# A change to a kernel

A Trainium2 kernel in raw Bass. Each change is traced through the code before it is run; then its result is given, and at the end why.

## The inputs

From the reference program:

~~~python
kernel_name = 'mk_macaron_d1_jaxref_r8_69a2a2'
_drawn_inputs = setup_inputs
def setup_inputs(seed: int=0):
    np.random.seed(seed)
    _w = jnp.asarray
    def _L0_attn_setup():
        import jax, jax.numpy as jnp
        import numpy as np
        COSINE_SIM_SCALE = 8.0
        LN_EPS = 1e-05
        HEADS = 8
        def _l2norm(t, eps=1e-12):
            return t * jax.lax.rsqrt(jnp.sum(t * t, axis=-1, keepdims=True) + eps)
        key = jax.random.key(seed)
        k1, k2, k3 = jax.random.split(key, 3)
        b, n, dim = (2, 256, 128)
        inner = 64
        return {'x': jax.random.normal(k1, (b, n, dim), dtype=jnp.float32), 'ln_w': jnp.ones((dim,), dtype=jnp.float32), 'ln_b': jnp.zeros((dim,), dtype=jnp.float32), 'w_qkv': jax.random.normal(k2, (dim, 3 * inner), dtype=jnp.float32) * 0.02, 'w_out': jax.random.normal(k3, (inner, dim), dtype=jnp.float32) * 0.02}
    _L0_attn_in = _L0_attn_setup()
    def _L0_ffn_setup():
        import jax, jax.numpy as jnp
        import numpy as np
        TEMPERATURE = 0.5
        CAPACITY_FACTOR = 1.25
        TOP_K = 1
        key = jax.random.key(seed)
        ks = jax.random.split(key, 5)
        B, S, D, H, E = (4, 256, 128, 256, 8)
        s = 0.02
        return {'x': jax.random.normal(ks[0], (B, S, D), jnp.float32), 'gate_w': jax.random.normal(ks[1], (E, D), jnp.float32) * s, 'gate_b': jnp.zeros((E,), jnp.float32), 'rms_w': jnp.ones((E,), jnp.float32), 'w1': jax.random.normal(ks[2], (E, D, H), jnp.float32) * s, 'b1': jnp.zeros((E, H), jnp.float32), 'w2': jax.random.normal(ks[3], (E, H, D), jnp.float32) * s, 'b2': jnp.zeros((E, D), jnp.float32)}
    _L0_ffn_in = _L0_ffn_setup()
    _d = {'L0_attn_x': _L0_attn_in['x'], 'L0_attn_ln_w': _L0_attn_in['ln_w'], 'L0_attn_ln_b': _L0_attn_in['ln_b'], 'L0_attn_w_qkv': _L0_attn_in['w_qkv'], 'L0_attn_w_out': _L0_attn_in['w_out'], 'L0_ffn_gate_w': _L0_ffn_in['gate_w'], 'L0_ffn_gate_b': _L0_ffn_in['gate_b'], 'L0_ffn_rms_w': _L0_ffn_in['rms_w'], 'L0_ffn_w1': _L0_ffn_in['w1'], 'L0_ffn_b1': _L0_ffn_in['b1'], 'L0_ffn_w2': _L0_ffn_in['w2'], 'L0_ffn_b2': _L0_ffn_in['b2']}
    _x0 = _d['L0_attn_x']
    _d['L0_attn_x'] = jax.random.normal(jax.random.fold_in(jax.random.key(seed), 1), (2, 1024, 128), dtype=_x0.dtype)
    del _x0
    return _d
def setup_inputs(seed=0):
    import zlib
    import numpy as np
    out = dict(_drawn_inputs(seed))
    spreads = {'L0_attn_ln_w': (1.0, 0.6),
     'L0_attn_ln_b': (0.0, 0.8),
     'L0_ffn_gate_b': (0.0, 0.8),
     'L0_ffn_rms_w': (1.0, 0.6),
     'L0_ffn_b1': (0.0, 0.1),
     'L0_ffn_b2': (0.0, 0.1)}
    factors = {'L0_attn_w_qkv': 4.813, 'L0_attn_w_out': 4.617, 'L0_ffn_gate_w': 8.0}
    for name, (base, spread) in spreads.items():
        noise = np.random.default_rng([zlib.crc32(name.encode()), seed]).standard_normal(out[name].shape)
        drawn = base * np.exp(spread * noise) if base else spread * noise
        out[name] = jnp.asarray(drawn.astype(out[name].dtype))
    for name, factor in factors.items():
        out[name] = (out[name] * factor).astype(out[name].dtype)
    return out
~~~

## The kernel

This version passes the check below. Parts that the changes do not touch are left out, as marked.

~~~python
from contextlib import ExitStack
import concourse.bass as bass
import numpy as np
from concourse import mybir
from concourse.alu_op_type import AluOpType as ALU
P = 128
BATCH, SEQ, DIM = 2, 1024, 128
TOKENS = BATCH * SEQ
TILES = TOKENS // P
GROUP_TILES = 4
GROUP = GROUP_TILES * P
GROUPS = TOKENS // GROUP
# ... lines 13 to 22 left out
QUADS = 2
ROW = 32
HALF = P // 2
SPREAD = ROW // QUADS
BLOCKS = GROUP // ROW
SCALE = 8.0
# ... lines 29 to 31 left out
S_SETS = 3
CORNER_SLOTS = 4
P_SLOTS = 8
PV_LAG = 3
PV_CLOSER = 35
FFN, ATT = 0, 1
Q_GROUPS = SEQ // GROUP
TURNS = 2 * (GROUPS - 1)
LAST = GROUPS - 1
# ... lines 41 to 65 left out
def score_items(q_group):
    full = [[(kt, 0, GROUP, 0)] for kt in range(GROUP_TILES * q_group)]
    d = GROUP_TILES * q_group
    later = [[(d, 64, 448, 0), (d + 3, 448, 64, 448)], [(d + 1, 192, 320, 0), (d + 2, 320, 192, 320)]]
    corners = [(d + i, P * i, HALF, HALF * (i // 2)) for i in range(GROUP_TILES)]
    return full + later + [corners]
def build(nc, x, ln_w, ln_b, w_qkv, w_out, gate_w, gate_b, rms_w, w1, b1, w2, b2, out):
# ... lines 73 to 79 left out
    with ctx:
        def sb(name, shape, dt=f32):
            return ctx.enter_context(nc.sbuf_tensor(name, shape, dt))
        def sem(name):
            return ctx.enter_context(nc.semaphore(name))
# ... lines 85 to 136 left out
        probs = sb("probs", [P, P_SLOTS, 2, GROUP])
# ... lines 138 to 142 left out
        turned_dram = [nc.dram_tensor(f"turned{n}", (P, GROUP), f32, kind="Internal").ap() for n in range(TURNS)]
        ps = ctx.enter_context(nc.psum_tensor("ps", [P, 8, GROUP], f32))
        x_in = [sem(f"x_in{g}") for g in range(GROUPS)]
        small_in, b2_in, rows_in, wqkv_in, wout_in = (sem(n) for n in ("small_in", "b2_in", "rows_in", "wqkv_in", "wout_in"))
        w1_in = [sem(f"w1_in{k}") for k in range(WEIGHT_PARTS)]
        w2_in = [sem(f"w2_in{k}") for k in range(WEIGHT_PARTS)]
        out_stored = sem("out_stored")
        const_self, const_ready = sem("const_self"), sem("const_ready")
        small_t, cols_ready = sem("small_t"), sem("cols_ready")
        first_half_t, first_half_hi = sem("first_half_t"), sem("first_half_hi")
        x_in_first, var_first, rstd_first = sem("x_in_first"), sem("var_first"), sem("rstd_first")
        w1_hi_ready, w1_ready = sem("w1_hi_ready"), sem("w1_ready")
        w2_hi_ready, w2_ready = sem("w2_hi_ready"), sem("w2_ready")
        bn_done, mv_done, var_done, rstd_done, xn_done, ln_t, xf_done = (
            [sem(f"{n}_{kind}") for kind in ("ffn", "att")]
            for n in ("bn_done", "mv_done", "var_done", "rstd_done", "xn_done", "ln_t", "xf_done"))
        hi_done, xT_ready = sem("hi_done"), sem("xT_ready")
        gate_mm, gate_logits_done, gate_self, gate_rms_done, gate_shifted, gate_tanh_done, gate_ready = (
            sem(n) for n in ("gate_mm", "gate_logits_done", "gate_self", "gate_rms_done", "gate_shifted", "gate_tanh_done",
                             "gate_ready"))
        up_done, gelu_done, h_hi_done, split_done, down_done = (
            sem(n) for n in ("up_done", "gelu_done", "h_hi_done", "split_done", "down_done"))
        cols_zero = sem("cols_zero")
        y_evac, y_t, resid = sem("y_evac"), sem("y_t"), sem("resid")
        qkv_mm, qkv_copied, sq_done, seed_done, newton_done, qkn_done, hi16_done, stack_done = (
            sem(n) for n in ("qkv_mm", "qkv_copied", "sq_done", "seed_done", "newton_done", "qkn_done", "hi16_done",
                             "stack_done"))
        stacks_in = [sem(f"stacks_in{p}") for p in range(GROUPS)]
# ... lines 171 to 177 stand in the diff
        job_filled, job_emptied = sem("job_filled"), sem("job_emptied")
        turned, bounced, early_hi = sem("turned"), sem("bounced"), sem("early_hi")
        features_in = {F: sem(f"features_in{F}") for F in range(GROUPS + 1, 2 * GROUPS)}
        y_in = {F: sem(f"y_in{F}") for F in range(GROUPS, 2 * GROUPS - 1)}
        units = [(b, qg, quad) for b in range(BATCH) for qg in range(Q_GROUPS) for quad in range(QUADS)]
        steps = []
        for u, (b, qg, quad) in enumerate(units):
            items = score_items(qg)
            for k, item in enumerate(items):
                for pair in range(2):
                    steps.append(dict(unit=u, b=b, qg=qg, quad=quad, pair=pair, item=item, first=(k == 0),
                                      last=(k == len(items) - 1), local=k, corners=(k == len(items) - 1),
                                      diagonal=any(kt >= GROUP_TILES * qg for kt, *_ in item)))
        masks_until, n_masks = [], 0
        for st in steps:
            n_masks += 2 if st["diagonal"] else 0
            masks_until.append(n_masks)
        quad_steps = len(steps) // 2
        quads_until_unit = [max(i for i, st in enumerate(steps) if st["unit"] == u) // 2 + 1 for u in range(len(units))]
        last_quad = [n - 1 for n in quads_until_unit]
        halves = ((0, 1), (2, 3))
        SEED_OPS = 4
        pairs = len(units) // QUADS
        first_of_pair = [0] + [quads_until_unit[QUADS * i - 1] for i in range(1, pairs)]
        q1, q2, q3 = first_of_pair[1:]
        jobs = [((q1, q1 + 1), "ln", LAST), ((q1 + 4, q1 + 5), "qkv", 0), ((q1 + 6, q1 + 7), "qkv", 1),
                ((q1 + 8, q1 + 9), "project", (0, 0)), ((q1 + 11, q1 + 12), "project", (0, 1)),
                ((q2 + 1, q2 + 3), "project", (1, 0)), ((q2 + 4, q2 + 5), "project", (1, 1)),
                ((q3, q3 + 1), "ffn_ln", 0), ((q3 + 5, q3 + 6), "project", (2, 0)),
                ((q3 + 8, q3 + 9), "project", (2, 1)), ((quad_steps, quad_steps), "project", (pairs - 1, None))]
        job_number = {(kind, arg): n for n, (_, kind, arg) in enumerate(jobs)}
        pieces_at = {quad: (n, piece) for n, (quads, *_) in enumerate(jobs[:-1]) for piece, quad in enumerate(quads)}
        gate_at = {q3 + 4: GROUPS, quad_steps - 3: GROUPS + 1}
        LATER_GATES = {0: GROUPS + 1, 2: GROUPS + 2, 3: GROUPS + 3}
        TANH_AT = 72
        def gate_of(layer, g):
# ... lines 214 to 223 stand in the diff
            at = jobs[n][0][0]
            return 13 - output_bank(steps[2 * min(at, quad_steps - 1)]["unit"] // QUADS)
        def pair_of_job(n):
            return steps[2 * min(jobs[n][0][0], quad_steps - 1)]["unit"] // QUADS
        by_dma = [("features", F) for F in range(GROUPS + 1, 2 * GROUPS)] + [("y", F) for F in range(GROUPS, 2 * GROUPS - 1)]
        turn_number = {what: n for n, what in enumerate(by_dma)}
        ALL_LANDED = 16 * P // ROW
        EARLY = GROUPS, GROUPS + 1
        def landing_slot(n):
            return w_raw[:, GROUP * n:GROUP * n + GROUP]
        def features(F):
            return xf[:, FFN, :] if F <= GROUPS else landing_slot(F - GROUPS - 1)
        def y_rows(F):
            return landing_slot(F - 1)
        def hi_until(F):
            return F + 1 if F < GROUPS else F + 1 - len(EARLY)
        def makes_features(F):
            return F + 1 if F < LAST else F + 2 if F in EARLY else None
        def pv_until(k):
            return k + 1 - (PV_LAG if k < PV_CLOSER else PV_LAG - 1)
        def v_part(quad):
            return slice(SPREAD * quad, SPREAD * quad + HEAD_DIM)
        def v_of(tiles, quad):
            return v_ones[:, tiles, 4 * quad:4 * quad + 4, v_part(quad)]
        def vector_rounds(layer, c, F):
            ends = isinstance(F, int) and F == 2 * GROUPS - 1 and c == CHUNKS - 1
            return c in VECTOR_ROUNDS[layer] and not ends
        def rounded_until(layer, F, c):
            first, second = (len(chunks) for chunks in VECTOR_ROUNDS)
            here = sum(i <= c for i in VECTOR_ROUNDS[layer])
            return first * F + here if layer == 0 else second * F + (first - second) * GROUPS + here
        def ffn_groups(eng, layer, group):
            for g in range(GROUPS):
                group(g)
        def schedule(layer, g):
            if layer == 1:
# ... lines 260 to 266 stand in the diff
        def corner_probs():
            return w_raw[:, V_CORNERS:].rearrange("p (s n h q) -> p s n h q", s=CORNER_SLOTS, n=GROUP_TILES, h=2)
        def corner_slot(unit, pair):
            return (2 * unit + pair) % CORNER_SLOTS
        def v_columns(qkv, quad):
            at = 2 * INNER + INNER // QUADS * quad
            return qkv[:, :, at:at + INNER // QUADS].rearrange("p t (h d) -> p t h d", h=4)
        def zero_fill(eng, tiles, done):
            eng.memset(v_ones[:, tiles, 0:4, HEAD_DIM + 1:ROW], 0.0).then_inc(done, 1)
            eng.memset(v_ones[:, tiles, 4:8, 0:SPREAD], 0.0).then_inc(done, 1)
            eng.memset(v_ones[:, tiles, 4:8, SPREAD + HEAD_DIM + 1:ROW], 0.0).then_inc(done, 1)
        def qkv_banks(p):
            return (BANK_KT, BANK_QT) if p == LAST - 1 else (BANK_QT, BANK_KT)
        def stack_words(stack):
            return stack[:, :, :].rearrange("p h r -> p (h r)").bitcast(f32)
        def newton_steps(p):
            return 3 if p >= LAST - 1 else 4
        def newton_until(p):
            return 3 * sum(newton_steps(i) for i in range(p + 1))
        def inverse_lengths(eng, p, rounds=range(3)):
            eng.wait_ge(seed_done, SEED_OPS * p + SEED_OPS)
            for step in rounds:
                done = newton_until(p - 1) + newton_steps(p) * step
                if done:
                    eng.wait_ge(newton_done, done)
                eng.tensor_tensor(newton[:, :], rnorm[:, :], rnorm[:, :], ALU.mult).then_inc(newton_done, 1)
                eng.wait_ge(newton_done, done + 1)
                eng.tensor_tensor(newton[:, :], newton[:, :], ss[:, :], ALU.mult).then_inc(newton_done, 1)
# ... lines 295 to 334 left out
        def _(sp):
# ... lines 336 to 367 left out
            def bounce(what, dst, done):
# ... lines 369 to 372 left out
                rows = turned_dram[n].rearrange("(u v) (i w z) -> w v i u z", v=ROW, w=P // ROW, z=ROW)
                for w in range(P // ROW):
                    sp.dma_start(dst[ROW * w:ROW * w + ROW, :].rearrange("p (i u z) -> p i u z", i=GROUP_TILES, z=ROW),
                                 rows[w]).then_inc(done, 16)
# ... lines 377 to 380 left out
            for parity, rows in enumerate((bottoms, tops)):
                unused = corner_probs()[rows, :, :, parity, :].rearrange("p s n q -> p (s n) q")
                nothing = o_scaled[rows, 0:2, :].rearrange("p b r -> p (b r)").unsqueeze(1)
                sp.dma_start(unused, nothing.to_broadcast([HALF, CORNER_SLOTS * GROUP_TILES, HALF])).then_inc(corners_zero, 16)
            v_by_parity = v_ones[:, :, :, :].rearrange("p (a b) h r -> p b a (h r)", b=2)
            for p in range(GROUPS):
# ... lines 387 to 390 left out
                for parity, rows in enumerate((tops, bottoms)):
                    sp.dma_start(v_corners()[rows, 2 * p:2 * p + 2, :, :].rearrange("p a h r -> p a (h r)"),
# ... lines 393 to 408 left out
        def _(pe):
            def ln_transpose(kind, n, others):
# ... lines 411 to 413 left out
                for i in range(GROUP_TILES):
                    m = pe.transpose(ps[:, BANK_LN, P * i:P * i + P], xn[:, kind, i, :], ident[:, :])
                m.then_inc(ln_t[kind], 1)
            def first_transposes(half, done):
                for i in halves[half]:
                    pe.wait_ge(xn_done[FFN], i + 1)
                    m = pe.transpose(ps[:, FIRST_BANKS[half], P * i:P * i + P], xn[:, FFN, i, :], ident[:, :])
                m.then_inc(done, 1)
            def gate_product(F, bank=BANK_GATE):
# ... lines 423 to 430 left out
                for strip in range(P // ROW):
                    m = pe.matmul(ps[ROW * strip:ROW * strip + ROW, bank, 0:GROUP_TILES * ROW],
                                  cols[:, COL_GATE:COL_GATE + ROW], tokens[:, strip, :, :], start=True, stop=True)
                m.then_inc(gate_mm, 1)
            def up(layer, F, c, g):
# ... lines 436 to 438 left out
                bank = ps[:, BANK_H + c % RING, :]
# ... lines 440 to 456 left out
            def down(layer, F, c):
                starts = isinstance(F, int) and F == 0 and c % 4 == 0
                w = slice(P * c, P * c + P)
                y = ps[:, BANK_Y, :]
# ... lines 461 to 472 left out
            def y_transposes(F, bank=BANK_YT, ln_groups=GROUPS, att_groups=LAST):
# ... lines 474 to 480 left out
                for i in range(GROUP_TILES):
                    m = pe.transpose(ps[:, bank, P * i:P * i + P], yT[:, P * i:P * i + P], ident[:, :])
                m.then_inc(y_t, 1)
            def ffn_group(layer, g):
                F = GROUPS * layer + g
                last = isinstance(g, int) and g == LAST
# ... lines 487 to 489 left out
                for c in range(CHUNKS):
# ... lines 491 to 494 left out
                    if c + LAG >= CHUNKS and not last:
# ... lines 496 to 511 left out
                    if operands and c == at["ln_transpose"] and not last:
# ... lines 513 to 518 left out
                    if operands and last and c == at["first_scores"]:
                        pe.wait_ge(stacks_in[0], 32)
                        pe.wait_ge(gelu_done, CHUNKS * GROUPS - 2)
                        scores(0)
                    if operands and last and c >= at["att_qkv"]:
                        if c == at["att_qkv"]:
                            pe.wait_ge(gelu_done, CHUNKS * GROUPS)
                        scores(1 + c - at["att_qkv"])
                    if operands and 1 <= g < LAST and c == at["att_qkv"]:
                        qkv_products(g - 1)
            def qkv_products(p):
                if p == 0:
                    pe.wait_ge(wqkv_in, 16)
                pe.wait_ge(xf_done[ATT], p + 1)
                pe.wait_ge(gate_logits_done, p + 2)
                if p:
                    pe.wait_ge(qkv_copied, p)
                for i in range(GROUP_TILES):
                    m = pe.matmul(ps[:, qkv_banks(p)[i // 2], 192 * (i % 2):192 * (i % 2) + 192], xf[:, ATT, P * i:P * i + P],
                                  wqkv_sb[:, :], start=True, stop=True)
                m.then_inc(qkv_mm, 1)
            def third_products(half):
                p = LAST - 1
                if half == 0:
                    pe.wait_ge(xf_done[ATT], p + 1)
                    pe.wait_ge(gate_logits_done, GROUPS)
                    pe.wait_ge(qkv_copied, p)
                for i in halves[half]:
                    m = pe.matmul(ps[:, qkv_banks(p)[half], 192 * (i % 2):192 * (i % 2) + 192], xf[:, ATT, P * i:P * i + P],
                                  wqkv_sb[:, :], start=True, stop=True)
                m.then_inc(qkv_mm if half else third_mm, 1)
# ... lines 550 to 567 stand in the diff
                pair = st["unit"] // QUADS
                bank = output_bank(pair)
                opens, closes = st["first"] and st["quad"] == 0, st["last"] and st["quad"] == QUADS - 1
                if opens and pair == 0:
                    pe.wait_ge(third_copied, 1)
                if opens and pair == 1:
                    pe.wait_ge(resid, GROUP_TILES * GROUPS)
                if opens and pair > 1:
                    pe.wait_ge(job_emptied, sum(quads[1] < k for quads, *_ in jobs))
                    pe.wait_ge(gate_logits_done, GROUPS + sum(quad < k for quad in gate_at))
                if st["diagonal"]:
                    pe.wait_ge(mask_done, masks_until[s + 1])
                else:
                    pe.wait_ge(exp_done, s + 2)
                if st["corners"]:
                    pe.wait_ge(corners_zero, 32)
                    pe.wait_ge(corners_in[Q_GROUPS * st["b"] + st["qg"]], 32)
                    first_pair = (SEQ // P * st["b"] + GROUP_TILES * st["qg"]) // 2
                    opening = st["qg"] == 0 and st["quad"] == 0
                    parts = [(0, slice(0, 1)), (0, slice(1, 2)), (1, slice(0, 2))] if opening else [(0, slice(0, 2)), (1, slice(0, 2))]
                    for n, tiles in parts:
                        for j in range(4):
                            where = ps[ROW * j:ROW * j + ROW, bank, 2 * P * n:2 * P * n + 2 * P].rearrange("p (b q) -> p b q", b=2)
                            m = pe.matmul(where[:, tiles, 0:HALF], v_corners()[:, first_pair + n, 4 * st["quad"] + j, :],
                                          corner_probs()[:, corner_slot(st["unit"], j // 2), 2 * (j % 2) + n, tiles, :],
                                          start=False, stop=(closes and n == 1))
                else:
                    for n, (kt, q0, width, at) in enumerate(st["item"]):
                        for j in range(4):
                            m = pe.matmul(ps[ROW * j:ROW * j + ROW, bank, q0:q0 + width],
                                          v_ones[:, SEQ // P * st["b"] + kt, 4 * st["quad"] + j, :],
                                          probs[:, (s + j // 2) % P_SLOTS, j % 2, at:at + width],
                                          start=(opens and n == 0), stop=False)
                m.then_inc(pv_done, 1)
            def fill(n, piece):
                quads, kind, arg = jobs[n]
                bank = ps[:, job_bank(n), :]
# ... lines 605 to 621 left out
                elif kind == "project":
                    pair, half = arg
                    pe.wait_ge(o_ready, pair + 1)
# ... lines 625 to 628 left out
            def keep_busy(times):
                for _ in range(times):
                    pe.matmul(ps[:, BANK_H + RING - 1, 0:P], ones[:, :], ones[:, :], start=True, stop=True)
            pe.wait_ge(const_self, 1)
            keep_busy(WARM_UP)
            pe.wait_ge(const_ready, 1)
            first_transposes(0, first_half_t)
            keep_busy(2)
            first_transposes(1, ln_t[FFN])
            pe.wait_ge(small_in, 64)
            pe.transpose(ps[:, BANK_GATE, 0:SMALL], small[:, :], ident[0:SMALL, 0:SMALL])
            pe.wait_ge(b2_in, 16)
            pe.matmul(ps[:, BANK_GATE, COL_B2:COL_B2 + 1], b2_sb[:, :], ones[0:EXPERTS, 0:1],
                      start=True, stop=True).then_inc(small_t, 1)
            keep_busy(2)
            for c in range(LAG):
                up(0, 0, c, 0)
            ffn_groups(nc.tensor, 0, lambda g: ffn_group(0, g))
            pe.wait_ge(wout_in, 16 * HEADS)
            def scores_of(s):
                st = steps[s]
                if st["first"] and s % 2 == 0:
                    pe.wait_ge(stacks_in[Q_GROUPS * st["b"] + st["qg"]], 32)
                if s == 4:
                    pe.wait_ge(resid, GROUP_TILES * LAST)
                    pe.wait_ge(xf_done[ATT], LAST)
                    pe.wait_ge(y_evac, GROUPS)
                    pe.wait_ge(xf_done[FFN], GROUPS)
                if s >= 4:
                    scores(s)
            def outputs(k):
# ... lines 660 to 666 stand in the diff
                        fill(*pieces_at[quad])
                    if quad in gate_at:
# ... lines 669 to 683 stand in the diff
                    y_transposes(LAST, BANK_YT_LAST)
            outputs(quad_steps)
            outputs(quad_steps + 1)
            ffn_groups(nc.tensor, 1, lambda g: ffn_group(1, g))
            for i, bank in enumerate(END_BANKS):
                pe.wait_ge(y_evac, 2 * GROUPS + i)
                pe.transpose(ps[:, bank, P * i:P * i + P], yT[:, P * i:P * i + P], ident[:, :]).then_inc(y_t, 1)
        @block.scalar
        def _(act):
            def turned_features(F):
                act.wait_ge(ln_t[FFN], F + 1)
                act.wait_ge(xT_ready, F)
                act.wait_ge(gate_mm, F)
                nc.scalar.activation(xf[:, FFN, :], ps[:, BANK_LN, :], ACT.Copy).then_inc(xf_done[FFN], 1)
                act.wait_ge(xf_done[FFN], F + 1)
            def high_features(F):
                g = F % GROUPS
                if F < GROUPS:
                    turned_features(F)
                else:
                    act.wait_ge(features_in[F], ALL_LANDED)
                nc.scalar.activation(xT_hi[:, g * GROUP:g * GROUP + GROUP], features(F), ACT.Copy).then_inc(hi_done, 1)
            def affine_features(p):
                act.wait_ge(ln_t[ATT], p + 1)
                act.wait_ge(qkv_mm, p)
                nc.scalar.activation(xf[:, ATT, :], ps[:, BANK_LN, :], ACT.Identity, bias=cols[:, COL_LNB:COL_LNB + 1],
                                     scale=cols[:, COL_LNW:COL_LNW + 1]).then_inc(xf_done[ATT], 1)
            def qkv_halves(p):
                return [(half, ps[:, qkv_banks(p)[half], 0:384].rearrange("p (t c) -> p t c", t=2)) for half in range(2)]
# ... lines 713 to 717 left out
            def copy_qkv(p):
# ... lines 719 to 724 left out
                for half, qkv in qkv_halves(p):
                    for quad in range(QUADS):
                        last = nc.scalar.activation(v_of(slice(4 * p + 2 * half, 4 * p + 2 * half + 2), quad),
                                                    v_columns(qkv, quad), ACT.Copy)
                last.then_inc(qkv_copied, 1)
            def high_stacks(p):
                act.wait_ge(qkn_done, 2 * p + 2)
                if p:
                    act.wait_ge(stacks_in[p - 1], 32)
                for dst, which in high_parts():
                    nc.scalar.activation(dst, twice(which), ACT.Copy).then_inc(hi16_done, 1)
            def gate_tanh_of(F):
                act.wait_ge(gate_shifted, F + 1)
                nc.scalar.activation(gate_tanh[:, :, :], gate_tmp[:, :, :], ACT.Tanh, scale=-1.0).then_inc(gate_tanh_done, 1)
            def gelu(layer, F, c):
                n = CHUNKS * F + c
                act.wait_ge(up_done, n + 1)
                slot = c % RING
                bias = cols[:, COL_B1 + c:COL_B1 + c + 1]
                if not (isinstance(n, int) and n < RING):
                    act.wait_ge(split_done, n - RING + 1)
                    act.wait_ge(down_done, n - RING + 1)
                first = nc.scalar.activation(h[:, slot, :], ps[:, BANK_H + slot, :], ACT.Gelu, bias=bias)
                if not vector_rounds(layer, c, F):
                    nc.scalar.activation(h_hi[:, slot, :], ps[:, BANK_H + slot, :], ACT.Gelu, bias=bias).then_inc(gelu_done, 1)
                else:
                    first.then_inc(gelu_done, 1)
            def exp_scores(s):
                act.wait_ge(scores_done, s + 1)
                if s >= P_SLOTS:
                    act.wait_ge(pv_done, (s - P_SLOTS) // 2 + 1)
# ... lines 756 to 762 stand in the diff
                    act.wait_ge(y_t, F)
                if F > GROUPS:
                    act.wait_ge(turned, turn_number["y", F - 1] + 1)
                at_end = isinstance(F, int) and F == 2 * GROUPS - 1
                width = P if at_end else GROUP
                for q0 in range(0, GROUP, width):
                    nc.scalar.activation(yT[:, q0:q0 + width], ps[:, BANK_Y, q0:q0 + width], ACT.Identity,
                                         bias=cols[:, COL_B2:COL_B2 + 1]).then_inc(y_evac, 1)
            def ffn_group(layer, g):
                F = GROUPS * layer + g
                last = isinstance(g, int) and g == GROUPS - 1
                first = isinstance(g, int) and g == 0
                operands = layer == 0
                at = schedule(layer, g)
                for c in range(CHUNKS):
                    if layer == 0 and first and c in (1, 2, 5):
                        weight_hi((1, 2, 5).index(c) + 1)
                    if operands and last and c == CHUNKS - LAG:
                        nc.scalar.activation(table_use[:, 1:2], ones[:, 0:1], ACT.Exp)
                        exp_scores(0)
                        affine_features(g - 1)
                    if operands and last and c == CHUNKS - LAG + 1:
                        exp_scores(1)
                        exp_scores(2)
                    if c == CHUNKS - 1:
                        evacuate_y(F)
                    if c + LAG < CHUNKS:
                        gelu(layer, F, c + LAG)
                    elif not last:
# ... lines 792 to 794 left out
                            square_qk(g - 2)
                        if c == at["qk_copy"]:
                            copy_qkv(g - 2)
                        if c == at["qk_high"]:
                            high_stacks(g - 2)
                    if operands and 1 <= g < LAST and c == at["att_copy"]:
                        affine_features(g - 1)
                    if makes_features(F) and c == at["ln_copy"]:
                        high_features(makes_features(F))
                    if c == at["gate_tanh"] and gate_of(layer, g) is not None:
                        gate_tanh_of(gate_of(layer, g))
            def weight_hi(k):
                part = slice(PART * k, PART * k + PART)
                act.wait_ge(w2_in[k], 16)
                nc.scalar.activation(w2_hi[:, part], w2_raw[:, part], ACT.Copy).then_inc(w2_hi_ready, 1)
            act.wait_ge(const_self, 3)
            nc.scalar.activation(table_use[:, 0:1], ones[:, 0:1], ACT.Gelu)
            act.wait_ge(first_half_t, 1)
            nc.scalar.activation(xT_hi[:, 0:GROUP // 2], ps[:, BANK_LN, 0:GROUP // 2], ACT.Copy).then_inc(first_half_hi, 1)
            act.wait_ge(ln_t[FFN], 1)
            nc.scalar.activation(xT_hi[:, GROUP // 2:GROUP], ps[:, FIRST_BANKS[1], GROUP // 2:GROUP], ACT.Copy).then_inc(hi_done, 1)
            weight_hi(0)
            act.wait_ge(cols_ready, 1)
            for c in range(LAG):
                gelu(0, 0, c)
            act.wait_ge(xT_ready, 1)
            for half in range(2):
                part = slice(GROUP // 2 * half, GROUP // 2 * half + GROUP // 2)
# ... lines 823 to 829 stand in the diff
            for c in range(LAG):
                gelu(1, GROUPS, c)
            ffn_groups(nc.scalar, 1, lambda g: ffn_group(1, g))
            third = GROUP_TILES * LAST + halves[1][0]
            act.wait_ge(resid, GROUP_TILES * GROUPS + third + 1)
            nc.scalar.dma_start(out_d[:, third:third + 1, :], x_sb[:, third:third + 1, :]).then_inc(out_stored, 16)
        @block.vector
        def _(dve):
            def x_tile(g, i):
                return x_sb[:, ds(4 * g + i, 1), :].rearrange("p a d -> p (a d)")
            def stats(kind, g, tiles):
                for i in tiles:
                    dve.bn_stats(bn_part[:, kind, i, :], x_tile(g, i)).then_inc(bn_done[kind], 1)
            def wait_stats(kind, n):
                dve.wait_ge(bn_done[kind], GROUP_TILES * n + GROUP_TILES)
                dve.wait_ge(rstd_done[kind], n)
            def aggregate(kind, tiles=range(GROUP_TILES)):
                for i in tiles:
                    dve.bn_aggr(mean_var[:, kind, i, :], bn_part[:, kind, i, :]).then_inc(mv_done[kind], 1)
            def normalise(kind, n, g, tiles=range(GROUP_TILES)):
                dve.wait_ge(rstd_done[kind], n + 1)
                if n <= GROUPS:
                    dve.wait_ge(ln_t[kind], n)
                for i in tiles:
                    dve.tensor_scalar(xn[:, kind, i, :], x_tile(g, i), mean_var[:, kind, i, 0:1], rstd[:, kind, i:i + 1],
                                      ALU.subtract, ALU.mult).then_inc(xn_done[kind], 1)
            def per_tile(v):
# ... lines 857 to 859 left out
            def gate_logits(F, bank=BANK_GATE):
                dve.wait_ge(gate_mm, F + 1)
                dve.transpose(gate_rows[:, :, :].rearrange("p t r -> p (t r)"),
                              ps[:, bank, 0:GROUP_TILES * ROW]).then_inc(gate_logits_done, 1)
# ... lines 864 to 918 left out
            def residual(F, g, tiles=range(GROUP_TILES), bank=BANK_YT, transposed=1):
# ... lines 920 to 925 left out
                for i in tiles:
                    xi = x_tile(g, i)
                    y = y_rows(F) if landed else ps[:, bank, :]
# ... lines 929 to 948 left out
            def copy_third():
                p = LAST - 1
                dve.wait_ge(qkn_done, 2 * p)
                for half, (made, copied) in enumerate(((third_mm, third_copied), (qkv_mm, qkv_copied))):
                    dve.wait_ge(made, p + 1 if half else 1)
                    qkv = ps[:, qkv_banks(p)[half], 0:384].rearrange("p (t c) -> p t c", t=2)
                    for quad in range(QUADS):
                        last = dve.tensor_copy(v_of(slice(4 * p + 2 * half, 4 * p + 2 * half + 2), quad), v_columns(qkv, quad))
# ... lines 957 to 969 left out
            def ffn_group(layer, g):
                F = GROUPS * layer + g
                last = isinstance(g, int) and g == LAST
# ... lines 973 to 977 left out
                for c in range(CHUNKS):
# ... lines 979 to 982 left out
                    elif not last:
# ... lines 984 to 1030 left out
                    if operands and last and c == CHUNKS - 1:
# ... lines 1032 to 1059 left out
            def first_halves():
                for half, landed in enumerate((x_in_first, x_in[0])):
# ... lines 1062 to 1065 left out
                    pair = slice(2 * half, 2 * half + 2)
                    dve.wait_ge(mv_done[FFN], 2 * half + 2)
                    dve.tensor_scalar(var_eps[:, FFN, pair], mean_var[:, FFN, pair, 1], LN_EPS, None,
# ... lines 1069 to 1087 left out
            def output(pair):
                dve.wait_ge(pv_done, quads_until_unit[QUADS * pair + QUADS - 1])
                dve.transpose(o_blocks[:, :, :].rearrange("p b r -> p (b r)"), ps[:, output_bank(pair), :]).then_inc(o_copied, 1)
                dve.wait_ge(o_copied, pair + 1)
                split_rows = o_blocks[:, :, :].rearrange("p b (q s) -> p b q s", q=QUADS)
                dve.reciprocal(rden[:, :, :], split_rows[:, :, :, HEAD_DIM]).then_inc(rden_done, 1)
                dve.wait_ge(rden_done, pair + 1)
                if pair == 0:
# ... lines 1096 to 1100 left out
                dve.wait_ge(o_scaled_done, pair + 1)
                if pair:
                    dve.wait_ge(job_filled, job_number["project", (pair - 1, 1)] + 1)
                dve.transpose(o_feat[:, :], o_scaled[:, :, :].rearrange("p b r -> p (b r)")).then_inc(o_ready, 1)
            def empty(n):
                _, kind, arg = jobs[n]
                bank = ps[:, job_bank(n), :]
# ... lines 1108 to 1112 left out
                elif kind == "qkv":
# ... lines 1114 to 1117 left out
                    for quad in range(QUADS):
                        last = dve.tensor_copy(v_of(slice(t0, t0 + 2), quad), v_columns(qkv, quad))
                    last.then_inc(job_emptied, 1)
# ... lines 1121 to 1125 left out
                elif kind == "project":
                    pair, half = arg
                    b, qg, _ = units[QUADS * pair]
# ... lines 1129 to 1143 left out
            for half, rounded in enumerate((first_half_hi, hi_done)):
                part = slice(GROUP // 2 * half, GROUP // 2 * half + GROUP // 2)
                dve.wait_ge(rounded, 1)
                low = dve.tensor_tensor(xT_lo[:, part], ps[:, FIRST_BANKS[half], part], xT_hi[:, part].bitcast(f32), ALU.subtract)
            low.then_inc(xT_ready, 1)
            dve.wait_ge(small_t, 1)
            dve.tensor_copy(cols[:, 0:SMALL + 1], ps[:, BANK_GATE, 0:SMALL + 1]).then_inc(cols_ready, 1)
# ... lines 1151 to 1163 left out
            for n, (_, kind, arg) in enumerate(jobs[:-1]):
# ... lines 1165 to 1205 left out
            for i, bank in enumerate(END_BANKS):
                residual(2 * GROUPS - 1, LAST, (i,), bank, transposed=i + 1)
        @block.gpsimd
        def _(pool):
# ... lines 1210 to 1230 left out
            def ffn_group(layer, g):
                F = GROUPS * layer + g
                last = isinstance(g, int) and g == LAST
# ... lines 1234 to 1257 left out
            pool.memset(stack_words(q_stack), 0.0).then_inc(const_self, 1)
            pool.memset(stack_words(k_stack), 0.0).then_inc(const_self, 1)
            pool.memset(wout_sb[:, :], 0.0).then_inc(const_self, 1)
            for quad in range(QUADS):
                one = SPREAD * quad + HEAD_DIM
                pool.memset(v_ones[:, :, 4 * quad:4 * quad + 4, one:one + 1], 1.0).then_inc(const_self, 1)
            pool.wait_ge(var_first, 1)
            pool.tensor_tensor(rstd[:, FFN, 0:2], var_eps[:, FFN, 0:2], neg_half[:, 0:1].to_broadcast([P, 2]),
                               ALU.pow).then_inc(rstd_first, 1)
            pool.wait_ge(var_done[FFN], 1)
            pool.tensor_tensor(rstd[:, FFN, 2:4], var_eps[:, FFN, 2:4], neg_half[:, 0:1].to_broadcast([P, 2]),
                               ALU.pow).then_inc(rstd_done[FFN], 1)
            zero_fill(pool, slice(TILES // 2, TILES), const_self)
            pool.wait_ge(w2_hi_ready, 1)
            pool.wait_ge(xn_done[FFN], GROUP_TILES)
            pool.tensor_tensor(w2_lo[:, 0:PART], w2_raw[:, 0:PART], w2_hi[:, 0:PART].bitcast(f32),
                               ALU.subtract).then_inc(w2_ready, 1)
            ffn_group(0, 0)
            for g in range(1, GROUPS):
                ffn_group(0, g)
            for s, st in enumerate(steps):
                if not st["diagonal"]:
                    continue
                pool.wait_ge(exp_done, s + 1)
                if st["corners"]:
                    if st["unit"] < 2:
                        pool.wait_ge(w1_ready, WEIGHT_PARTS)
                        pool.wait_ge(w2_ready, WEIGHT_PARTS)
# ... lines 1286 to 1292 stand in the diff
                                           channel_multiplier=-1).then_inc(mask_done, 1)
                    pool.wait_ge(mask_done, masks_until[s])
                else:
                    for _, _, _, at in st["item"]:
                        region = probs[:, s % P_SLOTS, :, at:at + HALF]
                        pool.affine_select(region, region, [[0, 2], [1, HALF]], ALU.is_ge, 0.0, base=HALF,
                                           channel_multiplier=-1).then_inc(mask_done, 1)
                if s == 7:
                    ln_twice(LAST)
                if s == 2 * last_quad[5] + 1:
                    ln_once(GROUPS)
                    ln_once(GROUPS + 1)
                if s == 2 * last_quad[6] + 1:
                    gate_root(GROUPS)
            ln_once(GROUPS + 2)
            ffn_groups(nc.gpsimd, 1, lambda g: ffn_group(1, g))
_INPUTS = ["L0_attn_x", "L0_attn_ln_w", "L0_attn_ln_b", "L0_attn_w_qkv", "L0_attn_w_out", "L0_ffn_gate_w", "L0_ffn_gate_b",
           "L0_ffn_rms_w", "L0_ffn_w1", "L0_ffn_b1", "L0_ffn_w2", "L0_ffn_b2"]
def kernel(**inputs):
    import concourse.bacc as bacc
    from concourse.bass_utils import run_bass_kernel_spmd
    nc = bacc.Bacc("TRN2", target_bir_lowering=False, num_devices=1)
    arrays, args = {}, []
    for name in _INPUTS:
        a = np.ascontiguousarray(inputs[name])
        arrays[f"in_{name}"] = a
        args.append(nc.dram_tensor(f"in_{name}", a.shape, mybir.dt.from_np(a.dtype), kind="ExternalInput").ap())
    out = nc.dram_tensor("out_x", (BATCH, SEQ, DIM), mybir.dt.float32, kind="ExternalOutput").ap()
    build(nc, *args, out)
    return run_bass_kernel_spmd(nc, [arrays], core_ids=[0]).results[0]["out_x"]
~~~

## The check

Each version is built for the chip and then run in the instruction-level simulator with its race detector on. The run must end, and the outputs must be finite and agree with the reference within bounds. A version can fail by a data race, a semaphore race, a deadlock, NaN or inf, wrong values, a read of memory that it has not written, or a refusal by the build. The simulator fills memory that was never written with NaN and refuses most reads of bytes that still belong to an earlier tile.

## Change 1, to the kernel above

~~~diff
--- before.py
+++ after.py
@@ -171,7 +171,7 @@
         scores_done, exp_done, mask_done, pv_done = (sem(n) for n in ("scores_done", "exp_done", "mask_done", "pv_done"))
         v_zero = sem("v_zero")
         third_mm, third_copied = sem("third_mm"), sem("third_copied")
-        corners_zero = sem("corners_zero")
+        corners_zero, corner_scores = sem("corners_zero"), sem("corner_scores")
         corners_in = [sem(f"corners_in{p}") for p in range(GROUPS)]
         o_copied, rden_done, o_scaled_done, o_ready = sem("o_copied"), sem("rden_done"), sem("o_scaled_done"), sem("o_ready")
         o_zero = sem("o_zero")
@@ -214,10 +214,16 @@
             return g if layer == 0 else LATER_GATES.get(g)
         def gate_product_of(layer, g):
             return g if layer == 0 else LATER_GATES.get(g) if g else None
+        issued = [s for s, st in enumerate(steps) if not (st["corners"] and st["pair"])]
+        place = {s: r for r, s in enumerate(issued)}
+        def exps_until(s):
+            return s + 2 if steps[s]["corners"] else s + 1
         def score_set(s):
-            return s % 2 if s < 4 else (s - 2) % S_SETS
+            r = place[s]
+            return r % 2 if r < 4 else (r - 2) % S_SETS
         def set_reader(s):
-            return s - 2 if s in (2, 3) else None if s == 4 or s < 2 else s - S_SETS
+            r = place[s]
+            return issued[r - 2] if r in (2, 3) else None if r == 4 or r < 2 else issued[r - S_SETS]
         def output_bank(pair):
             return 7 - pair % 2
         def job_bank(n):
@@ -260,7 +266,8 @@
                 return AT_FIRST if g == 0 else AT_END if g == LAST else AT_SECOND
             return (AT_ZERO, AT_ONE, AT_THIRD, AT_LAST)[g]
         def step_width(s):
-            return max(at + width for _, _, width, at in steps[s]["item"])
+            width = max(at + width for _, _, width, at in steps[s]["item"])
+            return 2 * width if steps[s]["corners"] else width
         V_CORNERS = TILES // 2 * HEADS * ROW
         def v_corners():
             return w_raw[:, 0:V_CORNERS].rearrange("p (a h r) -> p a h r", a=TILES // 2, h=HEADS)
@@ -550,18 +557,26 @@
             def scores(s):
                 st = steps[s]
                 if set_reader(s) is not None:
-                    pe.wait_ge(exp_done, set_reader(s) + 1)
-                for n, (kt, q0, width, at) in enumerate(st["item"]):
+                    pe.wait_ge(exp_done, exps_until(set_reader(s)))
+                products = [(st["pair"], n, 0) for n in range(len(st["item"]))]
+                if st["corners"]:
+                    products = [(pair, n, P * pair) for pair in range(2) for n in range(GROUP_TILES)]
+                for pair, n, offset in products:
+                    kt, q0, width, at = st["item"][n]
                     p = Q_GROUPS * st["b"] + st["qg"]
                     kp, k0 = Q_GROUPS * st["b"] + kt // GROUP_TILES, P * (kt % GROUP_TILES)
                     first_row, keys = (HALF * (n % 2), HALF) if st["corners"] else (0, P)
                     for hd in range(2):
-                        j = 2 * st["pair"] + hd
+                        j = 2 * pair + hd
+                        if pair == 1 and st["corners"] and n == 0 and hd == 0:
+                            pe.wait_ge(corner_scores, st["unit"] + 1)
                         rows = slice(ROW * j, ROW * j + ROW)
-                        m = pe.matmul(ps[first_row:first_row + keys, 2 * score_set(s) + hd, at:at + width],
+                        m = pe.matmul(ps[first_row:first_row + keys, 2 * score_set(s) + hd, offset + at:offset + at + width],
                                       kT[rows, kp, st["quad"], k0:k0 + keys],
                                       qT[rows, p, st["quad"], q0:q0 + width], start=True, stop=True)
-                m.then_inc(scores_done, 1)
+                    if st["corners"] and pair == 0 and n == GROUP_TILES - 1:
+                        m.then_inc(corner_scores, 1)
+                m.then_inc(scores_done, 2 if st["corners"] else 1)
             def pv(k):
                 s = 2 * k
                 st = steps[s]
@@ -660,7 +675,7 @@
                 for quad in range(max(pv_until(k - 1), 0), pv_until(k)):
                     if quad == quad_steps - 1:
                         for c in range(LAG):
-                            pe.wait_ge(exp_done, len(steps) - 2 + c // 2 + 1)
+                            pe.wait_ge(exp_done, len(steps))
                             up(1, GROUPS, c, 0)
                     pv(quad)
                     if quad in pieces_at:
@@ -669,15 +684,12 @@
                         pe.wait_ge(job_emptied, sum(quads[1] <= quad for quads, *_ in jobs))
                         gate_product(gate_at[quad], 13 - output_bank(steps[2 * quad]["unit"] // QUADS))
             for k in range(quad_steps):
-                short = steps[2 * k]["last"] and k < quad_steps - 1
                 if k == PV_LAG - 1:
                     third_products(0)
                 scores_of(2 * k)
-                if short:
-                    outputs(k)
-                scores_of(2 * k + 1)
-                if not short:
-                    outputs(k)
+                if not steps[2 * k]["corners"]:
+                    scores_of(2 * k + 1)
+                outputs(k)
                 if k == PV_LAG - 1:
                     third_products(1)
                 if k == PV_LAG:
@@ -756,7 +768,7 @@
                 width = step_width(s)
                 bank = 2 * score_set(s)
                 nc.scalar.activation(probs[:, s % P_SLOTS, :, 0:width], ps[:, bank:bank + 2, 0:width], ACT.Exp,
-                                     scale=SCALE).then_inc(exp_done, 1)
+                                     scale=SCALE).then_inc(exp_done, 2 if steps[s]["corners"] else 1)
             def evacuate_y(F):
                 act.wait_ge(down_done, CHUNKS * F + CHUNKS)
                 if 0 < F <= GROUPS:
@@ -823,7 +835,7 @@
                 copied = nc.scalar.activation(xf[:, FFN, part], ps[:, FIRST_BANKS[half], part], ACT.Copy)
             copied.then_inc(xf_done[FFN], 1)
             ffn_groups(nc.scalar, 0, lambda g: ffn_group(0, g))
-            for s in range(3, len(steps)):
+            for s in issued[3:]:
                 exp_scores(s)
                 if s == TANH_AT:
                     gate_tanh_of(GROUPS)
@@ -1286,7 +1298,7 @@
                     else:
                         pool.wait_ge(pv_done, quads_until_unit[st["unit"] - 2])
                     for n, rows in enumerate((slice(0, HALF), slice(HALF, P))):
-                        packed = probs[rows, s % P_SLOTS, :, 0:P]
+                        packed = probs[rows, (s - st["pair"]) % P_SLOTS, :, P * st["pair"]:P * st["pair"] + P]
                         spread = corner_probs()[rows, corner_slot(st["unit"], st["pair"]), :, n, :]
                         pool.wait_ge(mask_done, masks_until[s] - 2 + n)
                         pool.affine_select(spread, packed, [[0, GROUP_TILES], [1, HALF]], ALU.is_ge, 0.0, base=0,
~~~

### Trace

1. The hunks in order.
 - Semaphores: adds `corner_scores`.
 - Maps: `issued`, `place` and `exps_until` are new; `score_set` and `set_reader` now count issued steps, so PSUM banks 0 to 5 are assigned differently.
 - `step_width`: doubled for corner steps.
 - `scores`: one corner call now makes both pairs' products, pair 1 at column offset 128, with a `corner_scores` wait between them and `scores_done` raised by 2.
 - `outputs`: the early `up` waits for `exp_done` at `len(steps)`.
 - Main PE loop: corner quads issue one scores call; the `short` reordering goes.
 - `exp_scores`: `exp_done` raised by 2 for corners.
 - ACT loop: walks `issued[3:]`.
 - Pool: `packed` reads the even step's `probs` slot, columns `P * pair` onward.

2. Step numbers. `Q_GROUPS` is 2, so `score_items` gives 3 items for qg 0 and 7 for qg 1. The eight units take 3, 3, 7, 7, 3, 3, 7, 7 quads: 40 quads, 80 steps. Corner quads are 2, 5, 12, 19, 22, 25, 32, 39. The dropped steps are 5, 11, 25, 39, 45, 51, 65, 79. So `place` gives 4→4, 6→5, 7→6, 8→7, 10→9, 12→10 and 78→71.

3. Do set and reader agree? r = 0..3 use sets 0, 1, 0, 1; r = 4 uses 2; r = 5, 6, 7 use 0, 1, 2. Readers: r = 2 and 3 name `issued[0]` and `issued[1]`; r = 5 names `issued[2]` = step 2, set 0; r = 6 names step 3, set 1; r = 7 names step 4, set 2. After that r and r - 3 share a set by construction. r = 4 has no reader, but `if s == 4:` still waits on `resid`, `xf_done` and `y_evac` before set 2 is first used, and step 4 is still issued. No dropped step is looked up in the printed lines: the PE loop skips `scores_of(2 * k + 1)` for corners and ACT walks `issued`.

4. Do the counts stay consistent? `exp_done` after step 3 is 4, after corner 4 it is 6, after step 6 it is 7. `exps_until(4)` is 6, `exps_until(6)` is 7. `scores_done` runs the same way: `act.wait_ge(scores_done, s + 1)` asks 5 for step 4 and is met at 6; step 6 asks 7. Pool asks 5 for step 4 and 6 for step 5; both are met by the one jump 4→6, which comes after the whole activation. `pv` for a plain quad asks s + 2, unchanged. Last trip: step 78 takes the count from 78 to 80. Each of these two semaphores, `exp_done` and `scores_done`, has one producer engine, so no wait can be met by a wrong increment.

5. Is an increment of 2 legal on a compute instruction? The Trainium skill's overview says that compute semaphores increment by 1, set against 16 for DMA. `then_inc` carries an amount argument, and no printed check refuses 2. The wording leaves a risk that the printed lines do not settle; it is not evidence of a refusal.

6. Do both pairs in one bank collide? Pair 0 uses row strips j = 0 and 1, into banks 2·set and 2·set + 1. Pair 1 uses j = 2 and 3 in the same two banks. The Trainium skill's PSUM page says that two TensorE writes from different row tiles of one tiling mode into one bank × quadrant collide. Before the first pair 1 product stands `pe.wait_ge(corner_scores, st["unit"] + 1)`. The increment sits on the last product of pair 0 (n = 3, hd = 1, since `m` is taken after the hd loop). The TensorE page states that matmuls complete in program order, so this covers j = 0 as well. Unit 0 waits for 1, unit 7 for 8, with one increment per unit already issued above the wait. Inside a pair each row strip keeps its own bank. That closes the collision, and the self-wait cannot hang.

7. Does `start=True` in pair 1 damage pair 0? It clears bits, not data, and each element receives one product, with no accumulation. Pair 0's columns 0:128 keep their values.

8. Is everything that exp reads written? Corner items are (d + i, 128i, 64, 64·(i // 2)). n = 0 and 1 fill rows 0:64 and 64:128 at columns 0:64; n = 2 and 3 fill columns 64:128. Pair 1 repeats this at 128:256. `step_width` is 2·128 = 256, so `ps[:, bank:bank + 2, 0:256]` is fully written, within a 512-column bank. The destination `probs[:, s % P_SLOTS, :, 0:256]` fits in 512.

9. Does Pool read the right bytes? Step 5: `(s - st["pair"]) % P_SLOTS` is slot 4, columns 128:256, where exp of step 4 put strips j = 2, 3. Step 4 reads slot 4, columns 0:128. Each `packed` is still [64, 2, 128] with the same inner order, so `spread` is filled as before; `corner_slot` still uses the pair. Step 79 reads slot 78 % 8 = 6, the slot that step 78 wrote.

10. Can slot 4 be overwritten early? Step 12 reuses it after `pv_done` at (12 - 8) // 2 + 1 = 3, that is quad 2. That `pv` waits on `masks_until[5]`, which covers Pool's reads for both pairs. In the other direction, corner step 10 writes slot 2 after `pv_done` 2, quad 1, which read slots 2 and 3. Both directions close.

11. Does the PE order deadlock? Outputs for k < 35 run quad k - 3 after scores of quad k. Exp of quad k needs pv of quad k - 4, issued at `outputs(k - 1)`, before those scores. Scores of quad k need only earlier exps. Quad 2: `third_products(0)`, `scores(4)`, an empty `outputs(2)`, `third_products(1)`. `pv(0)` waits on `third_copied`, raised from `third_mm` already issued. At k = 35 quads 32 and 33 run after scores of quad 35. Pool's `quads_until_unit[unit - 2]` wait asks only for a unit two back. No cycle appears.

12. The early `up`. In `outputs(41)` before `pv(39)`, the PE waits for `exp_done` 80. Exp of step 78 needs `pv_done` 36, quad 35, already issued in `outputs(37)`; quads 36 to 38 follow before quad 39. Step 78 now has r = 71, set 69 % 3 = 0, banks 0 and 1; steps 77 and 76 have sets 2 and 1. A wait for all 80 frees every score bank whichever ones `up` uses; the bank constants are in lines left out and are not needed for this.

13. ACT extras. `issued[3]` is step 3, following exps 0, 1, 2 in `ffn_group`. `TANH_AT` = 72 is quad 36 in unit 7, not a corner, so the tanh is still met.

14. Weighing. Every changed count, bank and slot closes on a printed line. The riskiest new access is pair 1's products into banks just written by pair 0 from other row strips, closed by `pe.wait_ge(corner_scores, st["unit"] + 1)`. What remains is the increment of 2, where a builder refusal is possible but unsupported by the code. The forecast is a pass.

Verdict before the run: it passes the check (chance of passing: 86 in 100).

### Result

The version passed the check. It also gave the right result on a Trainium2 chip.

## Why change 1 passed

A near version failed with a data race:

~~~text
PsumBankConflict: PSUM bank conflict (core 0): PE WRITE(ps) and the earlier PE WRITE(ps) both use PSUM bank 4, partitions 0-31, and nothing orders them: the earlier instruction is PE instruction #486 and engine PE is only synchronized with PE instructions through #475. PSUM collision: two Tensor Engine matmuls from different row tiles (stationary operands at SBUF partitions 0 and 64, tiling mode 32x64) write the same PSUM bank quadrant (partitions 0-63 and 0-63) without ordering. The PE array runs different row tiles of one tiling mode concurrently; on trn2 this is NRT error 1004 (PSUM_COLLISION) at 4 or more fp32 columns per matmul and silently wrong sums at 1-2 columns.
[cut]
~~~

From that version to this one:

~~~diff
--- before.py
+++ after.py
@@ -172,5 +172,5 @@
         v_zero = sem("v_zero")
         third_mm, third_copied = sem("third_mm"), sem("third_copied")
-        corners_zero = sem("corners_zero")
+        corners_zero, corner_scores = sem("corners_zero"), sem("corner_scores")
         corners_in = [sem(f"corners_in{p}") for p in range(GROUPS)]
         o_copied, rden_done, o_scaled_done, o_ready = sem("o_copied"), sem("rden_done"), sem("o_scaled_done"), sem("o_ready")
@@ -569,8 +569,12 @@
                     for hd in range(2):
                         j = 2 * pair + hd
+                        if pair == 1 and st["corners"] and n == 0 and hd == 0:
+                            pe.wait_ge(corner_scores, st["unit"] + 1)
                         rows = slice(ROW * j, ROW * j + ROW)
                         m = pe.matmul(ps[first_row:first_row + keys, 2 * score_set(s) + hd, offset + at:offset + at + width],
                                       kT[rows, kp, st["quad"], k0:k0 + keys],
                                       qT[rows, p, st["quad"], q0:q0 + width], start=True, stop=True)
+                    if st["corners"] and pair == 0 and n == GROUP_TILES - 1:
+                        m.then_inc(corner_scores, 1)
                 m.then_inc(scores_done, 2 if st["corners"] else 1)
             def pv(k):
~~~

The riskiest point is that a corner call now puts both pairs' products into the same two banks. Both write `2 * score_set(s) + hd`, pair 1 at column offset 128. Pair 0's stationary rows start at partitions 0 and 32, pair 1's at 64 and 96, so the two pairs use different row tiles. In the kernel before the change, the two steps of a quad had different score sets and therefore different banks.

The message states the rule and the PSUM page agrees: two TensorE writes from different row tiles of one tiling mode into one bank quadrant must be ordered, even at different columns. Queue order does not provide that.

What keeps it right is `pe.wait_ge(corner_scores, st["unit"] + 1)` before pair 1's first product, met by `m.then_inc(corner_scores, 1)` on pair 0's last. Matmuls complete in program order, as the TensorE page states, so this one increment covers all of pair 0.

The near version lacks exactly these lines and the semaphore. It failed on bank 4 with stationary operands at 0 and 64: likely the `hd` 0 products of j = 0 and j = 2 in step 4, whose set is (4 - 2) % 3 = 2. The message does not name the steps.

The trace in hindsight. Step 6 decided it, with the same hazard and line that the near version's run confirms.

Step 11 is false in "Scores of quad k need only earlier exps". `scores_of` also waits on `stacks_in` at a unit's first step, and on `resid`, `xf_done` and `y_evac` at step 4; the corner call waits on `corner_scores`. Whether every `stacks_in` producer escapes a cycle rests partly on left-out lines, so that step's "No cycle appears" was incompletely shown. The run ended, which settles it.

Step 5's open doubt is settled too: an increment of 2 was built, simulated and gave the right result on the chip. The bank constants behind `up` in step 12 remain unprinted.

To carry over. When matmuls from different row strips in one tiling mode are packed into one PSUM bank, even at disjoint columns, check for a wait that covers the earlier strip's last matmul, or an explicit drain, before the later strip's first write to the same quadrant.
